# Causal linear attention block followed by a top-two mixture-of-experts layer

A Trainium2 kernel in raw Bass, and a series of changes to it. Each change is traced through the code, then its result is given.

The kernel runs one block of code per engine, and the blocks are ordered only by named semaphores. The first phase is a loop of `UNITS` units of `UB = 4` sequences: the vector engine takes statistics, the pool turns them into `rstd1` and `shift1`, the scalar engine normalizes and copies, and the tensor engine projects, scores and accumulates in PSUM. For each unit the router's two choices become row numbers, and the pool's `dispatch` scatters token rows to `by_expert` in DRAM with indirect DMAs. The second phase walks `TILES` tiles of rows: the sync engine loads a tile transposed, the tensor engine runs `gate_up` and `down` with weights split into high and low fp16 parts, and the scalar and vector engines form the hidden values. The pool scatters the results to `by_token`, and the sync engine loads them back and stores the final sum.

## The inputs

The reference program's inputs, by name, type and shape:

~~~text
x: float32 [32, 128, 128]
ctx_1024: float32 [32, 128, 128]
L0_xattn_Wq: float32 [128, 128]
L0_xattn_bq: float32 [128]
L0_xattn_Wk: float32 [128, 128]
L0_xattn_bk: float32 [128]
L0_xattn_Wv: float32 [128, 128]
L0_xattn_bv: float32 [128]
L0_xattn_Wo: float32 [128, 128]
L0_xattn_bo: float32 [128]
L0_ffn_conf_w: float32 [8, 128]
L0_ffn_conf_b: float32 [8]
L0_ffn_gate_w: float32 [8, 512, 128]
L0_ffn_up_w: float32 [8, 512, 128]
L0_ffn_down_w: float32 [8, 128, 512]
L0_ffn_wealth: float32 [8]
~~~

## The kernel

This version passes the check below. Parts that the changes do not touch are left out, as marked.

~~~python
from contextlib import ExitStack
import concourse.bass as bass
from concourse import mybir
ALU = mybir.AluOpType
ACT = mybir.ActivationFunctionType
AX_X = mybir.AxisListType.X
F32 = mybir.dt.float32
F16 = mybir.dt.float16
BF16 = mybir.dt.bfloat16
U32 = mybir.dt.uint32
I32 = mybir.dt.int32
P = 128
WSCALE = 64.0
EPS = 1e-5
def attention_moe_kernel(nc, x_tok, ctx_t, qk_pack, vo_pack, w_pack, out_tok):
    L, NB, D = x_tok.shape
    E, _, I3 = w_pack.shape
    I = I3 // 3
    H, HD = 16, D // 16
    UB = 4
    UNITS = NB // UB
    UT = UB * L
    CH = 64
    NCH = UB * L // CH
    RG = 4
    RJ = 2 * RG
    SPAN = L + CH
    IC = I // P
    HC = IC // 2
    TOP = 2
    NT = NB * L
    TB = 2
    TT = TB * P
    REGION = NT + TT
    ROW = D + 2
    BLOCKS = (NT * TOP + E * (P - 1)) // P
    SINGLES = E + 1
    PAIRS = -(-(BLOCKS - SINGLES) // TB)
    TILES = PAIRS + SINGLES
    FULL_UNITS = UNITS - 2
    FULL = (FULL_UNITS * UT * TOP - E * (TT - 1)) // TT
    LATER = TILES - FULL
    LATER_PAIRS = PAIRS - FULL
    SEGS = 2 * E
    FAR = 4.0 * NT
    assert L == P and D == P and E == UNITS and HD == 8 and L == 2 * CH
    with ExitStack() as ctx:
        def sb(name, shape, dt=F32):
            return ctx.enter_context(nc.sbuf_tensor(name, shape, dt))
        def sem(name):
            return ctx.enter_context(nc.semaphore(name))
# ... lines 52 to 86 left out
        Z = sb("Z", [P, UT])
# ... lines 88 to 151 left out
        W = 3 * IC * P
        w_hi = sb("w_hi", [P, E * W], F16)
        w_lo = sb("w_lo", [P, E * W], F16)
        METAS = 8
        row_meta = sb("row_meta", [P, METAS, TB, 2])
        row_number = row_meta[:].rearrange("p m s c -> p (m s c)").bitcast(U32).rearrange("p (m s c) -> p m s c", m=METAS, s=TB)
        xgT = sb("xgT", [P, 4, 2, TT], F16)
        silu = sb("silu", [P, 2, HC * TT])
        silu_warm = sb("silu_warm", [P, 1])
        hid = sb("hid", [P, 2, HC * TT])
        hid_hi = sb("hid_hi", [P, 2, 2, HC * TT], F16)
        hid_lo = Kexp[0][:].rearrange("p c j s -> p (c j s)").bitcast(F16)[:, 0:4 * HC * TT].rearrange("p (k q t) -> p k q t", k=2, q=2)
        y_sb = sb("y_sb", [P, 4, TB, P])
        def halves_of(held, n):
            dims = " ".join("abcd"[:len(held.shape) - 1])
            flat = held[:].rearrange(f"p {dims} -> p ({dims})").bitcast(F16)
# ... lines 168 to 174 left out
        BACK = UNITS // 2 * UB * TOP * P
        y_back = [w[:, 0:2 * BACK].bitcast(F32).rearrange("p (u b s d) -> p u b s d", u=UNITS // 2, b=UB, s=TOP)
                  for w in (w_hi, w_lo)]
        by_expert = nc.dram_tensor("by_expert", (E * REGION + TT, ROW), F32, kind="Internal").ap()
        by_expert_halves = by_expert.bitcast(F16)
        by_token = nc.dram_tensor("by_token", (NT * TOP, D), F32, kind="Internal").ap()
        low_banks = [ctx.enter_context(nc.psum_tensor(f"bank{i}", [P, 512], F32)) for i in range(2)]
        scores4 = ctx.enter_context(nc.psum_tensor("scores4", [P, RG, 512], F32))
        high_banks = [ctx.enter_context(nc.psum_tensor(f"bank{i}", [P, 512], F32)) for i in range(6, 8)]
# ... lines 184 to 269 left out
        FULL_TABLE = 11
        TABLE = 22
        ROWS_AT = 19
        N_EARLY = 12
        N_MADE = 32
        def units(engine, body):
            for u in range(UNITS):
                body(u, u % 2)
# ... lines 278 to 280 left out
        def size(i):
            return 1 if isinstance(i, int) and i >= PAIRS else TB
        def blocks(i):
            return TB * i if not isinstance(i, int) else TB * min(i, PAIRS) + max(0, i - PAIRS)
        def half_slot(i, q):
            return q if size(i) == TB else blocks(i) % 2
# ... lines 287 to 290 left out
        def at_least(i, n):
            return not isinstance(i, int) or i >= n
        def before_end(i, n=TILES):
            return not isinstance(i, int) or i < n
# ... lines 295 to 298 left out
        def tail_bank(u):
            return bank[4] if last(u) else bank[7]
        def first(u):
            return isinstance(u, int) and u == 0
        def last(u):
            return isinstance(u, int) and u == UNITS - 1
        @block.sync
        def _(sp):
# ... lines 307 to 335 left out
            def load_tile(i, k):
# ... lines 337 to 352 left out
                sp.dma_start_transpose(xgT[:, k, :, 0:size(i) * P], by_expert_halves[bass.ds(at, size(i) * P), 0:2 * D]).then_inc(xgT_loaded[k], 16)
                sp.dma_start(row_meta[:, i % METAS, 0:size(i)], by_expert[bass.ds(at, size(i) * P), D:D + 2].rearrange("(s p) r -> p s r", s=size(i))).then_inc(meta_loaded[i % METAS], 16)
            SINGLE_AT = FULL + 1
            def load_single(j):
# ... lines 357 to 360 left out
                held = single_w[j]
                sp.dma_start(held[:, 0:W1], w_hi[:, bass.ds(col, W1)]).then_inc(single_loaded[j], 16)
                sp.dma_start(held[:, W1:2 * W1], w_lo[:, bass.ds(col, W1)]).then_inc(single_loaded[j], 16)
            def load_step(i, k):
                load_tile(i, k)
# ... lines 366 to 369 left out
            for k in range(4):
                sp.wait_ge(y_stored[k], 16 * sum(size(i) for i in range(k, TILES, 4)))
            back = by_token.rearrange("(u b t s) d -> u t b s d", u=UNITS, b=UB, s=TOP)
            for u in range(UNITS):
                sp.dma_start(y_back[u % 2][:, u // 2], back[u]).then_inc(y_loaded[u], 16)
            for u in range(UNITS):
                sp.wait_ge(out_done, u + 1)
                sp.dma_start(out_tok[:, bass.ds(u * UB, UB), :], x_all[:, bass.ds(u * UB, UB), :]).then_inc(stored, 16)
            sp.wait_ge(stored, 16 * UNITS)
        @block.gpsimd
        def _(pool):
            n_made = [0]
            def made(ins):
                ins.then_inc(const_made, 1)
                n_made[0] += 1
                pool.wait_ge(const_made, n_made[0])
            def rstd(mv_done, mv, ve, nm, ve_done, rs, rs_done, shift, shift_done, u):
                pool.wait_ge(mv_done, UB * (u + 1))
                pool.tensor_tensor(nm[:], zero[:], mv[:, :, 0], ALU.subtract).then_inc(ve_done, 1)
                pool.tensor_tensor(ve[:], mv[:, :, 1], eps[:], ALU.add).then_inc(ve_done, 1)
                pool.wait_ge(ve_done, 2 * u + 2)
                pool.tensor_tensor(rs[:], ve[:], minus_half[:], ALU.pow).then_inc(rs_done, 1)
                pool.wait_ge(rs_done, u + 1)
                pool.tensor_tensor(shift[:], nm[:], rs[:], ALU.mult).then_inc(shift_done, 1)
            def front(u):
                rstd(mv1_done, mv1, ve1, nm1, ve1_done, rstd1, rstd1_done, shift1, shift1_done, u)
            def tail(u):
                rstd(mv2_done, mv2, ve2, nm2, ve2_done, rstd2, rstd2_done, shift2, shift2_done, u)
            def tail_weights(u, par):
                pool.wait_ge(vexp_act, u + 1)
                pool.tensor_tensor(vsum[:], vexp[:], ones[:, 0:UB], ALU.add).then_inc(vsum_done, 1)
                pool.wait_ge(vsum_done, u + 1)
                pool.tensor_tensor(wts[:], vsum[:], minus_one[:], ALU.pow).then_inc(wts_done, 1)
                pool.wait_ge(wts_done, u + 1)
                if u >= 2:
                    pool.wait_ge(dispatched[par], 16 * UB * TOP * (u // 2))
                pool.tensor_tensor(token_rows[par][:, :, 0, D], wts[:], per_scale[:], ALU.mult).then_inc(weights_done, 1)
                pool.wait_ge(weights_done, TOP * u + 1)
                pool.tensor_tensor(token_rows[par][:, :, 1, D], token_rows[par][:, :, 0, D], vexp[:], ALU.mult).then_inc(weights_done, 1)
            def tail_rows(u, par):
                pool.wait_ge(row_hi_done, u + 1)
                for s in range(TOP):
                    pool.tensor_tensor(row_halves[par][:, :, s, D:2 * D], x2hat[par][:], row_halves[par][:, :, s, 0:D], ALU.subtract).then_inc(row_lo_done, 1)
                if not first(u):
                    pool.wait_ge(id_next, u)
                pool.tensor_tensor(row_ids[par][:, :, :, D + 1], pair_id[:], unit_start[:], ALU.add).then_inc(row_id_done, 1)
            def dispatch(u, batches):
                if 0 in batches:
                    pool.wait_ge(row_lo_done, TOP * (u + 1))
                    pool.wait_ge(weights_done, TOP * (u + 1))
                    pool.wait_ge(rows_to_done, u + 1)
                    pool.wait_ge(row_id_done, u + 1)
                    pool.tensor_tensor(unit_start[:], unit_start[:], unit_ids[:], ALU.add).then_inc(id_next, 1)
                for b in batches:
                    for s in range(TOP):
                        pool.indirect_dma_start(by_expert, bass.IndirectOffsetOnAxis(ap=rows_to[u % 2][:, s, b:b + 1], axis=0),
                                                token_rows[u % 2][:, b, s, :], None).then_inc(dispatched[u % 2], 16)
            def body(u, par):
                if not last(u):
                    front(u + 1)
                else:
                    dispatch(u - 2, range(UB - 1))
                if not first(u):
                    tail(u - 1)
                if u >= 2 and not last(u):
                    dispatch(u - 2, range(UB - 1))
                if u >= 2:
                    dispatch(u - 2, range(UB - 1, UB))
                if not first(u):
                    tail_weights(u - 1, 1 - par)
                    tail_rows(u - 1, 1 - par)
            made(pool.memset(ones[:], 1.0))
            made(pool.affine_select(ident[:], ones[:], [[1, P]], ALU.is_equal, 0.0, base=0, channel_multiplier=-1))
            made(pool.memset(minus_half[:], -0.5))
            made(pool.memset(eps[:], EPS))
            made(pool.memset(minus_one[:], -1.0))
            made(pool.memset(per_scale[:], 1.0 / WSCALE))
# ... lines 447 to 470 left out
            made(pool.memset(unit_ids[:], TOP * UT))
            made(pool.memset(unit_start[:], 0))
            made(pool.memset(pad_row[:], 0.0))
            made(pool.memset(pad_row[:, D + 1:D + 2], FAR))
            made(pool.tensor_copy(pad_row[:, D + 1:D + 2].bitcast(U32), pad_row[:, D + 1:D + 2]))
            units(pool, body)
            dispatch(UNITS - 2, range(UB - 1))
            tail(UNITS - 1)
            dispatch(UNITS - 2, range(UB - 1, UB))
            def tile_step(i, k):
                pool.wait_ge(y_done, blocks(i + 1))
                for s in range(size(i)):
                    pool.indirect_dma_start(by_token, bass.IndirectOffsetOnAxis(ap=row_number[:, i % METAS, s, 1:2], axis=0),
                                            y_sb[:, k, s, :], None, bounds_check=NT * TOP - 1,
                                            oob_is_err=False).then_inc(y_stored[k], 16)
                if i == 3:
                    tail_rows(UNITS - 1, (UNITS - 1) % 2)
                if i == 4:
                    tail_weights(UNITS - 1, (UNITS - 1) % 2)
                if 5 <= i < 5 + UB:
                    dispatch(UNITS - 1, [i - 5])
            tiles(pool, tile_step)
        @block.scalar
        def _(act):
            def weights(u, par, m):
                act.wait_ge(w_loaded[par], 16 * (u // 2) + 16)
                act.activation(w_hi[:, bass.ds(u * (3 * I) + m * I, I)], w_raw[par][:, m, :], ACT.Copy, scale=WSCALE).then_inc(whi_done, 1)
            def norm(dst, u, rs, shift, done):
                for b in range(UB):
                    act.activation(dst[:, b, :], x_all[:, bass.ds(u * UB + b, 1), :].rearrange("p o d -> p (o d)"),
                                   ACT.Identity, bias=shift[:, b:b + 1], scale=rs[:, b:b + 1]).then_inc(done, 1)
            def front_norm(u):
                act.wait_ge(shift1_done, u + 1)
                if not first(u):
                    act.wait_ge(xT_ps, u)
                norm(xhat, u, rstd1, shift1, xhat_done)
            def tail_norm(u, par):
                act.wait_ge(shift2_done, u + 1)
                if u >= 2:
                    act.wait_ge(row_lo_done, TOP * (u - 1))
                norm(x2hat[par], u, rstd2, shift2, x2hat_done)
            def front_copy_x(u):
                act.wait_ge(xT_ps, u + 1)
                act.activation(xT[:], bank[0][:], ACT.Copy).then_inc(xT_copied, 1)
            def front_neg(u, m):
                ps, ready, bneg = ((bank[1], k_ps, bk_neg), (bank[0], q_ps, bq_neg))[m]
                act.wait_ge(ready, u + 1)
                act.activation(expn[:, m, :], ps[:], ACT.Relu, bias=bneg[:], scale=-1.0).then_inc(neg_done, 1)
            def front_exp(u, m):
                act.wait_ge(neg_done, 2 * u + m + 1)
                act.activation(expn[:, m, :], expn[:, m, :], ACT.Exp, scale=-1.0).then_inc(exp_done, 1)
            def front_keys(u, par, js):
                act.wait_ge(qk_done, 2 * u + 1)
                if not (isinstance(u, int) and u < 2):
                    act.wait_ge(scores_ps, UB * (u - 1))
                for j in js:
                    act.activation(Kexp[par][:, :, j, :], kT[:].rearrange("p (c s) -> p c s", s=CH), ACT.Copy,
                                   scale=headmask[:, j:j + 1]).then_inc(kexp_done, 1)
# ... lines 529 to 537 left out
            def tail_rows(u, par):
                act.wait_ge(x2hat_done, UB * (u + 1))
                if u >= 2:
                    act.wait_ge(dispatched[par], 16 * UB * TOP * (u // 2))
                act.activation(row_halves[par][:, :, :, 0:D], x2hat[par][:].unsqueeze(2).to_broadcast([P, UB, TOP, D]), ACT.Copy).then_inc(row_hi_done, 1)
            def tail_exp1(u):
                act.wait_ge(lg_ps, u + 1)
                act.activation(conf_e[:], tail_bank(u)[:, 0:UB * E].rearrange("p (b e) -> p b e", b=UB), ACT.Exp, scale=-1.0).then_inc(lg_exp, 1)
            def tail_exp2(u):
                act.wait_ge(vdiff_done, u + 1)
                if not first(u):
                    act.wait_ge(weights_done, TOP * u)
                act.activation(vexp[:], vdiff[:], ACT.Exp).then_inc(vexp_act, 1)
            def body(u, par):
                off_scores(u, 0)
                for m in range(3):
                    weights(u, par, m)
                if not last(u):
                    front_neg(u + 1, 0)
                    front_exp(u + 1, 0)
                    front_norm(u + 1)
                off_scores(u, 1)
                if not last(u):
                    front_keys(u + 1, 1 - par, range(2))
                    front_copy_x(u + 1)
                if not first(u):
                    tail_norm(u - 1, 1 - par)
                if not last(u):
                    front_neg(u + 1, 1)
                    front_exp(u + 1, 1)
                off_scores(u, 2)
                if not first(u):
                    tail_x2(u - 1, 1 - par)
                if not last(u):
                    front_keys(u + 1, 1 - par, range(2, 4))
                if not first(u):
                    tail_exp1(u - 1)
                off_scores(u, 3)
                if not first(u):
                    tail_exp2(u - 1)
                    tail_rows(u - 1, 1 - par)
            act.wait_ge(const_dve, 5)
            front_neg(0, 0)
            front_norm(0)
            front_exp(0, 0)
            front_copy_x(0)
            front_keys(0, 0, range(2))
            front_neg(0, 1)
            front_exp(0, 1)
            units(act, body)
            def results(i, kk):
                act.wait_ge(y_ps, i + 1)
                act.wait_ge(meta_loaded[i % METAS], 16 * (i // METAS) + 16)
                if at_least(i, 4):
                    act.wait_ge(y_stored[kk], stored_before(i))
                for s in range(size(i)):
                    act.activation(y_sb[:, kk, s, :], bank[6 + kk % 2][:, s * P:(s + 1) * P], ACT.Copy,
                                   scale=row_meta[:, i % METAS, s, 0:1]).then_inc(y_done, 1)
            def silu_of(i, q):
                step = blocks(i) + q
                act.wait_ge(gate_ps, step + 1)
                if at_least(i, 1):
                    act.wait_ge(hid_done, step - 1)
                slot = half_slot(i, q)
                act.activation(silu[:, slot, :], bank[slot], ACT.Silu, scale=1.0 / WSCALE).then_inc(silu_done, 1)
            def high(i, k, q):
                act.wait_ge(hid_done, blocks(i) + q + 1)
                if at_least(i, 2):
                    act.wait_ge(y_ps, i - 1)
                slot = half_slot(i, q)
                act.activation(hid_hi[:, k % 2, slot, :], hid[:, slot, :], ACT.Copy).then_inc(hi_done, 1)
            def tile_step(i, k):
                if before_end(i):
                    silu_of(i, 0)
                    if size(i) == TB:
                        silu_of(i, 1)
                        if i == 4:
                            tail_exp1(UNITS - 1)
                    high(i, k, 0)
                if at_least(i, 1):
                    results(i - 1, (k - 1) % 4)
                if before_end(i) and size(i) == TB:
                    high(i, k, 1)
                if i == 1:
                    tail_norm(UNITS - 1, (UNITS - 1) % 2)
                if i == 2:
                    tail_x2(UNITS - 1, (UNITS - 1) % 2)
                if i == 3:
                    tail_rows(UNITS - 1, (UNITS - 1) % 2)
# ... lines 627 to 631 left out
        def _(dve):
            def stats(u, st, st_done):
                for b in range(UB):
                    dve.bn_stats(st[:, b, :], x_all[:, bass.ds(u * UB + b, 1), :].rearrange("p o d -> p (o d)")).then_inc(st_done, 1)
            def aggregate(mv, st, mv_done):
                for b in range(UB):
# ... lines 638 to 640 left out
            def front_stats(u, par):
                dve.wait_ge(x_loaded[par], 16 * (u // 2) + 16)
                carry(0)
                stats(u, stats1, stats1_done)
            def front_aggregate(u):
                dve.wait_ge(stats1_done, UB * (u + 1))
                carry(1)
                aggregate(mv1, stats1, mv1_done)
# ... lines 649 to 652 left out
            def tail_aggregate(u):
                dve.wait_ge(stats2_done, UB * (u + 1))
                carry(3)
                aggregate(mv2, stats2, mv2_done)
            def elu_k(u, par):
                dve.wait_ge(exp_done, 2 * u + 1)
                dve.scalar_tensor_tensor(kT[:], bank[1][:], bk_one[:], expn[:, 0, :], ALU.add, ALU.max).then_inc(qk_done, 1)
            def elu_q(u, par):
                dve.wait_ge(exp_done, 2 * u + 2)
                dve.scalar_tensor_tensor(qT[par][:], bank[0][:], bq_one[:], expn[:, 1, :], ALU.add, ALU.max).then_inc(qk_done, 1)
            def front_v(u, par):
                for half in range(2):
                    dve.wait_ge(v_ps, 2 * u + half + 1)
                    for a in range(2):
                        rows = slice(a * CH, a * CH + CH)
                        cs = slice(half * NCH // 2, (half + 1) * NCH // 2)
                        src = value_bank(u, half)[rows, :].rearrange("p (c g a k) -> p c g a k", g=RJ, a=2, k=HD)[:, :, :, a, :]
                        dst = Vexp[par][rows, cs, :, a * HD:(a + 1) * HD]
                        bvv = bv_b[rows, :].rearrange("p (g a k) -> p g a k", g=RJ, a=2)[:, :, a, :]
                        dve.tensor_tensor(dst, src, bvv.unsqueeze(1).to_broadcast([CH, NCH // 2, RJ, HD]), ALU.add).then_inc(vexp_done, 1)
            def front_z(u, par):
                if not first(u):
                    dve.wait_ge(o_done, u)
                for b in range(UB):
                    cols = slice(b * L, (b + 1) * L)
                    dve.tensor_tensor_scan(Z[:, cols], ones[:], qT[par][:, cols], 0.0, ALU.mult, ALU.add).then_inc(z_done, 1)
                dve.wait_ge(z_done, UB * (u + 1))
                dve.reciprocal(Z[:], Z[:]).then_inc(rz_done, 1)
            def mask_scores(u, b):
                dve.wait_ge(off_done, UB * u + b + 1)
                if b >= 2 or not first(u):
                    dve.wait_ge(av_done, UB * u + b - 1)
                for at in (0, L):
                    dve.tensor_tensor(Pm[:, b % 2, :, at:at + CH].rearrange("p (r j) t -> p r j t", r=RG),
                                      score_groups[:, :, :, at:at + CH],
                                      causal[:].unsqueeze(1).unsqueeze(1).to_broadcast([P, RG, 2, CH]), ALU.mult).then_inc(diag_done, 1)
            def tail_o(u, par):
                dve.wait_ge(av_done, UB * (u + 1))
                dve.wait_ge(rz_done, u + 1)
                dve.tensor_tensor(oT[:], bank[6][:], Z[:], ALU.mult).then_inc(o_done, 1)
            def tail_x1(u):
                dve.wait_ge(ao_ps, u + 1)
                xu = x_all[:, bass.ds(u * UB, UB), :]
                dve.tensor_tensor(xu, tail_bank(u).rearrange("p (b d) -> p b d", b=UB), xu, ALU.add).then_inc(x1_done, 1)
            ROUTER = 10
            def tail_bids(u):
                step = [ROUTER * u]
                def done(ins, wait=True):
                    ins.then_inc(router, 1)
                    step[0] = step[0] + 1
                    if wait:
                        dve.wait_ge(router, step[0])
                dve.wait_ge(lg_exp, u + 1)
                done(dve.tensor_scalar(conf[:], conf_e[:], 1.0, None, ALU.add))
# ... lines 707 to 711 left out
                dve.wait_ge(top_done, UB * (u + 1))
                dve.tensor_tensor(vdiff[:], top[:, :, 1], top[:, :, 0], ALU.subtract).then_inc(vdiff_done, 1)
            def tail_choose(u):
                step = [ROUTER * u + 3]
                def done(ins, wait=True):
                    ins.then_inc(router, 1)
                    step[0] = step[0] + 1
                    if wait:
                        dve.wait_ge(router, step[0])
                for b in range(UB):
                    done(dve.max_index(topi[:, b, :], top[:, b, :], bids[:, b, :]), wait=(b == UB - 1))
                for s in range(TOP):
                    done(dve.tensor_tensor(hot[:, s], iota8[:].unsqueeze(1).to_broadcast([P, UB, E]),
                                           topi[:, :, s:s + 1].to_broadcast([P, UB, E]), ALU.is_equal), wait=(s == 1))
                done(dve.tensor_tensor(chosen[:], hot[:, 0], hot[:, 1], ALU.add))
            def tail_place(u):
                dve.wait_ge(rank_ps, u + 1)
                dve.tensor_tensor(rank[:], tail_bank(u)[:, 64:64 + UB * E].rearrange("p (b e) -> p b e", b=UB),
                                  region[:].unsqueeze(1).to_broadcast([P, UB, E]), ALU.add).then_inc(placing, 1)
                dve.tensor_reduce(chosen_sum[:], chosen[:].rearrange("p b e -> p e b"), AX_X, ALU.add).then_inc(placing, 1)
                dve.wait_ge(placing, 3 * u + 2)
                dve.tensor_tensor(place[:], hot[:], rank[:].unsqueeze(1).to_broadcast([P, TOP, UB, E]), ALU.mult).then_inc(placing, 1)
                dve.tensor_tensor(before[:], before[:], chosen_sum[:], ALU.add).then_inc(before_done, 1)
                dve.wait_ge(placing, 3 * u + 3)
                if u >= 2:
                    dve.wait_ge(dispatched[u % 2], 16 * UB * TOP * (u // 2))
                with nc.allow_low_precision(reason="a row's number is a whole number, exact in any of the types"):
                    dve.tensor_reduce(rows_to[u % 2][:], place[:], AX_X, ALU.add).then_inc(rows_to_done, 1)
            def weights(u, par, m):
                dve.wait_ge(whi_done, 3 * u + m + 1)
                cols = bass.ds(u * (3 * I) + m * I, I)
                dve.scalar_tensor_tensor(w_lo[:, cols], w_raw[par][:, m, :], WSCALE, w_hi[:, cols], ALU.mult, ALU.subtract).then_inc(wlo_done, 1)
            n_full = [0]
            def full_entry(ins):
                ins.then_inc(full_table, 1)
                n_full[0] += 1
                dve.wait_ge(full_table, n_full[0])
# ... lines 749 to 765 left out
            n_table = [0]
            def entry(ins):
                ins.then_inc(table, 1)
                n_table[0] += 1
# ... lines 770 to 803 left out
            def body(u, par):
                if not first(u):
                    tail_o(u - 1, 1 - par)
                if last(u):
                    full_segments()
                if first(u):
                    mask_scores(u, 0)
                elif not last(u):
                    front_stats(u + 1, 1 - par)
                    front_aggregate(u + 1)
                if not last(u):
                    front_v(u + 1, 1 - par)
                if not first(u):
                    mask_scores(u, 0)
                if last(u):
                    full_tiles()
                if not first(u):
                    tail_x1(u - 1)
                    tail_stats(u - 1)
                    tail_aggregate(u - 1)
                if not last(u):
                    elu_k(u + 1, 1 - par)
                mask_scores(u, 1)
                front_z(u, par)
                mask_scores(u, 2)
                if not last(u):
                    elu_q(u + 1, 1 - par)
                for m in range(3):
                    weights(u, par, m)
                if not first(u):
                    tail_bids(u - 1)
                    tail_choose(u - 1)
                mask_scores(u, 3)
                if not first(u):
                    tail_place(u - 1)
            def first_keys(js):
                dve.wait_ge(qk_done, 1)
                for j in js:
                    dve.tensor_scalar(Kexp[0][:, :, j, :], kT[:].rearrange("p (c s) -> p c s", s=CH), headmask[:, j:j + 1], None,
                                      ALU.mult).then_inc(kexp_done, 1)
            dve.memset(Vexp[0][:], 0.0)
            front_stats(0, 0)
            front_aggregate(0)
            dve.wait_ge(qk_loaded, 16)
            for b_c, b_n, b_1 in ((bk_c, bk_neg, bk_one), (bq_c, bq_neg, bq_one)):
                dve.tensor_scalar(b_n[:], b_c, -1.0, None, ALU.mult).then_inc(const_dve, 1)
                dve.tensor_scalar(b_1[:], b_c, 1.0, None, ALU.add).then_inc(const_dve, 1)
            dve.wait_ge(const_made, N_EARLY)
            dve.tensor_reduce(headmask[:], headsel[:].rearrange("p r j -> p j r"), AX_X, ALU.add).then_inc(const_dve, 1)
            dve.memset(Vexp[1][:], 0.0)
            dve.wait_ge(const_dve, 5)
            elu_k(0, 0)
            first_keys(range(2, 4))
            front_stats(1, 1)
            front_aggregate(1)
            elu_q(0, 0)
            dve.wait_ge(const_loaded, 16)
            front_v(0, 0)
            dve.wait_ge(const_made, N_MADE)
            units(dve, body)
            tail_o(UNITS - 1, (UNITS - 1) % 2)
            def hidden(i, k, q):
                step, slot = blocks(i) + q, half_slot(i, q)
                dve.wait_ge(silu_done, step + 1)
                dve.wait_ge(up_ps, step + 1)
                if at_least(i, 1):
                    dve.wait_ge(lo_done, step - 1)
                dve.scalar_tensor_tensor(hid[:, slot, :], bank[2 + slot], 1.0 / WSCALE, silu[:, slot, :],
                                         ALU.mult, ALU.mult).then_inc(hid_done, 1)
            def low(i, k, q):
                slot = half_slot(i, q)
                dve.wait_ge(hi_done, blocks(i) + q + 1)
                dve.tensor_tensor(hid_lo[:, k % 2, slot, :], hid[:, slot, :], hid_hi[:, k % 2, slot, :], ALU.subtract).then_inc(lo_done, 1)
            def tile_step(i, k):
                hidden(i, k, 0)
# ... lines 879 to 911 left out
        def _(pe):
            def front_transpose_x(u):
                pe.wait_ge(xhat_done, UB * (u + 1))
                if not first(u):
                    pe.wait_ge(vexp_done, 4 * u + 4)
                for b in range(UB):
                    ins = pe.transpose(bank[0][:, b * L:(b + 1) * L], xhat[:, b, :], ident[:])
                ins.then_inc(xT_ps, 1)
            def front_project_k(u, par):
                if u < 2:
                    pe.wait_ge(ctx_loaded[par], 16)
                else:
                    pe.wait_ge(vexp_done, 4 * u + 2)
                pe.matmul(bank[1], Wk_s, cT[par][:], start=True, stop=True).then_inc(k_ps, 1)
            def front_project_q(u):
                pe.wait_ge(xT_copied, u + 1)
                pe.matmul(bank[0], Wq_s, xT[:], start=True, stop=True).then_inc(q_ps, 1)
            def front_values(u, par, half):
                pe.wait_ge(ctx_loaded[par], 16 * (u // 2) + 16)
                if u == 1 and half == 0:
                    pe.wait_ge(vexp_done, 2)
                elif not first(u):
                    pe.wait_ge(qk_done, 2 * u - 1 + half)
                for c in range(half * NCH // 2, (half + 1) * NCH // 2):
                    ps = value_bank(u, half)[:, (c % 4) * P:(c % 4 + 1) * P]
                    for a in range(2):
                        ins = pe.matmul(ps[a * CH:(a + 1) * CH, :], cT[par][:, c, :], Wv_s, start=True, stop=True)
                ins.then_inc(v_ps, 1)
            def scores(u, par, b):
                if b == 0:
                    pe.wait_ge(kexp_done, 4 * (u + 1))
                    pe.wait_ge(qk_done, 2 * (u + 1))
                if b >= 1 or not first(u):
                    pe.wait_ge(diag_done, 2 * (UB * u + b))
                for j in range(2):
                    for h in range(2):
                        c = 2 * b + h
                        at, n = (0, L) if h == 0 else (L, CH)
                        for r in range(RG):
                            rows = slice(32 * r, 32 * r + 32)
                            ins = pe.matmul(scores4[:, r, j * SPAN + at:j * SPAN + at + n], Kexp[par][rows, c, 2 * j:2 * j + 2, :],
                                            qT[par][rows, c * CH:c * CH + n], start=(j == 0 and h == 0), stop=True, skip_group_check=True)
                ins.then_inc(scores_ps, 1)
            def values(u, par, b):
                if b == 0:
                    pe.wait_ge(vexp_done, 4 * (u + 1))
                    if not first(u):
                        pe.wait_ge(o_done, u)
                pe.wait_ge(diag_done, 2 * (UB * u + b + 1))
                for h in range(2):
                    c = 2 * b + h
                    at, n = (0, L) if h == 0 else (L, CH)
                    for j in range(2):
                        for r in range(RG):
                            ins = pe.matmul(bank[6][32 * r:32 * r + 32, c * CH:c * CH + n], Vexp[par][:, c, 2 * r:2 * r + 2, :].rearrange("p g k -> p (g k)")[:, 16 * j:16 * j + 32],
                                            Pm[:, b % 2, 2 * r + j, at:at + n],
                                            start=(b == 0 and h == 0 and j == 0), stop=(h == 1 and j == 1), skip_group_check=True)
                ins.then_inc(av_done, 1)
# ... lines 970 to 993 left out
            def tail_rank(u):
# ... lines 995 to 1002 left out
                pe.matmul(ps.rearrange("p (b e) -> p b e", b=UB), ones_b[:], before[:].unsqueeze(1).to_broadcast([P, UB, E]),
                          start=False, stop=True, skip_group_check=True).then_inc(rank_ps, 1)
            def body(u, par):
                if last(u):
                    full_count()
                if not first(u):
                    tail_out(u - 1)
                if not last(u):
                    front_project_k(u + 1, 1 - par)
                if first(u):
                    front_values(1, 1, 0)
                    front_values(1, 1, 1)
                scores(u, par, 1)
                values(u, par, 0)
                if not last(u):
                    front_transpose_x(u + 1)
                    front_project_q(u + 1)
                scores(u, par, 2)
                if not first(u):
                    tail_x2(u - 1, 1 - par)
                values(u, par, 1)
                if u < UNITS - 2:
                    front_values(u + 2, par, 0)
                if not first(u):
                    tail_logits(u - 1)
                scores(u, par, 3)
                values(u, par, 2)
                if not first(u):
                    tail_rank(u - 1)
                if u < UNITS - 2:
                    front_values(u + 2, par, 1)
                values(u, par, 3)
                if not last(u):
                    scores(u + 1, 1 - par, 0)
            pe.wait_ge(qk_loaded, 16)
            front_project_k(0, 0)
            pe.wait_ge(const_loaded, 16)
            front_values(0, 0, 0)
            pe.wait_ge(const_made, 2)
            front_transpose_x(0)
            front_project_q(0)
            front_values(0, 0, 1)
            scores(0, 0, 0)
            pe.wait_ge(const_dve, 5)
            pe.wait_ge(const_made, N_MADE)
            units(pe, body)
            def all_count():
                pe.wait_ge(before_done, UNITS)
                pe.matmul(tail_bank(UNITS - 1)[:, 96:96 + E], ones_b[:], before[:], start=True, stop=True).then_inc(count_ps, 1)
            def weights_of(i, col, at):
                if i < PAIRS:
                    return w_hi[:, bass.ds(col + at, P)], w_lo[:, bass.ds(col + at, P)]
                held = single_w[i - PAIRS]
                return held[:, at:at + P], held[:, W1 + at:W1 + at + P]
            def gate_up(i, k, col):
                if i >= PAIRS:
                    pe.wait_ge(single_loaded[i - PAIRS], 32)
                pe.wait_ge(xgT_loaded[k], 16 * (i // 4) + 16)
                n = size(i) * P
                per = IC // size(i)
                x_hi, x_lo = xgT[:, k, 0, 0:n], xgT[:, k, 1, 0:n]
                for q in range(size(i)):
                    slot = half_slot(i, q)
                    if at_least(i, 1):
                        pe.wait_ge(hid_done, blocks(i) + q - 1)
                    for m, ready in ((0, gate_ps), (1, up_ps)):
                        for c in range(per):
                            ps = bank[2 * m + slot][:, c * n:(c + 1) * n]
                            high, low = weights_of(i, col, m * I + (q * per + c) * P)
                            pe.matmul(ps, high, x_hi, start=(c == 0), stop=False, skip_group_check=True)
                            pe.matmul(ps, high, x_lo, start=False, stop=False, skip_group_check=True)
                            ins = pe.matmul(ps, low, x_hi, start=False, stop=True, skip_group_check=True)
                        ins.then_inc(ready, 1)
            def down(i, k, col):
                pe.wait_ge(lo_done, blocks(i + 1))
                if i == 1:
                    pe.wait_ge(rows_to_done, UNITS - 1)
                if at_least(i, 2):
                    pe.wait_ge(y_done, blocks(i - 1))
                n = size(i) * P
                per = IC // size(i)
                for c in range(IC):
                    high, low = weights_of(i, col, 2 * I + c * P)
                    slot = half_slot(i, c // per)
                    for s in range(size(i)):
                        ps = bank[6 + k % 2][:, s * P:(s + 1) * P]
                        h = slice((c % per) * n + s * P, (c % per) * n + (s + 1) * P)
                        pe.matmul(ps, hid_hi[:, k % 2, slot, h], high, start=(c == 0 and s == 0), stop=False, skip_group_check=True)
                        pe.matmul(ps, hid_hi[:, k % 2, slot, h], low, start=False, stop=False, skip_group_check=True)
                        ins = pe.matmul(ps, hid_lo[:, k % 2, slot, h], high, start=False, stop=(c == IC - 1), skip_group_check=True)
                ins.then_inc(y_ps, 1)
            def load_cols(i, n):
                _, cols = nc.values_load_multi_w_load_instructions(
                    cols_at[0:1, bass.ds(i, n + 1)], engines=(mybir.EngineType.PE,), min_val=0, max_val=(E - 1) * 3 * I,
                    skip_runtime_bounds_check_because="the table holds min(column, (E - 1) * 3 * I)")
                return cols
            def tile_steps(i, n):
                cols = load_cols(i, n)
                for j in range(n):
                    k = j % 4
                    gate_up(i + j, k, cols[1 + j])
                    if i + j == 0:
                        tail_out(UNITS - 1)
                    if i + j == 6:
                        tail_rank(UNITS - 1)
                    if at_least(i + j, 1):
                        down(i + j - 1, (k - 1) % 4, cols[j])
                    if i + j == 2:
                        tail_x2(UNITS - 1, (UNITS - 1) % 2)
                    if i + j == 3:
                        tail_logits(UNITS - 1)
                    if i + j == 7:
                        all_count()
                return cols[n]
            def single_step(i, col):
                gate_up(i, i % 4, None)
                down(i - 1, (i - 1) % 4, col)
            TURN = 8
            assert FULL % TURN == 0
            pe.wait_ge(wlo_done, 3 * E)
            pe.wait_ge(full_table, FULL_TABLE)
            col = None
            for i in range(0, PAIRS, TURN):
                if i == FULL:
                    pe.wait_ge(table, TABLE)
                col = tile_steps(i, min(TURN, PAIRS - i))
            for i in range(PAIRS, TILES):
                single_step(i, col)
            down(TILES - 1, (TILES - 1) % 4, None)
def kernel(**inputs):
    import numpy as _np
    import concourse.bacc as _bacc
    from concourse import mybir as _mybir
    from concourse.bass_utils import run_bass_kernel_spmd as _run
    g = {name: _np.asarray(a) for name, a in inputs.items()}
    n, length, width = g["x"].shape
    half = length // 2
    def rows(name):
        return _np.broadcast_to(g[name][None, :], (width, g[name].shape[0]))
    down = g["L0_ffn_down_w"]
# ... lines 1143 to 1154 left out
    for name, a in layout.items():
        a = _np.ascontiguousarray(a)
        arrays[f"in_{name}_dram"] = a
        args.append(nc.dram_tensor(f"in_{name}_dram", a.shape, _mybir.dt.from_np(a.dtype), kind="ExternalInput").ap())
    args.append(nc.dram_tensor("out_dram", (length, n, width), _mybir.dt.float32, kind="ExternalOutput").ap())
# ... lines 1160 to 1163 left out
~~~

## The check

Each version is built for the chip and then run in the instruction-level simulator with its race detector on. The run must end, and the outputs must be finite and agree with the reference within bounds. A version can fail by a data race (a PSUM bank conflict among them), a semaphore race, a deadlock, NaN or inf, wrong values, a read of memory that it has not written, or a refusal by the build. The simulator fills memory that was never written with NaN and refuses most reads of bytes that still belong to an earlier tile.

## Change 1, to the kernel above

~~~diff
--- before.py
+++ after.py
@@ -158,6 +158,7 @@
         xgT = sb("xgT", [P, 4, 2, TT], F16)
         silu = sb("silu", [P, 2, HC * TT])
         silu_warm = sb("silu_warm", [P, 1])
+        exp_warm = sb("exp_warm", [P, 1])
         hid = sb("hid", [P, 2, HC * TT])
         hid_hi = sb("hid_hi", [P, 2, 2, HC * TT], F16)
         hid_lo = Kexp[0][:].rearrange("p c j s -> p (c j s)").bitcast(F16)[:, 0:4 * HC * TT].rearrange("p (k q t) -> p k q t", k=2, q=2)
@@ -427,7 +428,9 @@
             def body(u, par):
                 if not last(u):
                     front(u + 1)
-                else:
+                if u >= 2:
+                    tail_rows(u - 2, par)
+                if last(u):
                     dispatch(u - 2, range(UB - 1))
                 if not first(u):
                     tail(u - 1)
@@ -437,7 +440,6 @@
                     dispatch(u - 2, range(UB - 1, UB))
                 if not first(u):
                     tail_weights(u - 1, 1 - par)
-                    tail_rows(u - 1, 1 - par)
             made(pool.memset(ones[:], 1.0))
             made(pool.affine_select(ident[:], ones[:], [[1, P]], ALU.is_equal, 0.0, base=0, channel_multiplier=-1))
             made(pool.memset(minus_half[:], -0.5))
@@ -474,6 +476,7 @@
             made(pool.memset(pad_row[:, D + 1:D + 2], FAR))
             made(pool.tensor_copy(pad_row[:, D + 1:D + 2].bitcast(U32), pad_row[:, D + 1:D + 2]))
             units(pool, body)
+            tail_rows(UNITS - 2, (UNITS - 2) % 2)
             dispatch(UNITS - 2, range(UB - 1))
             tail(UNITS - 1)
             dispatch(UNITS - 2, range(UB - 1, UB))
@@ -483,7 +486,7 @@
                     pool.indirect_dma_start(by_token, bass.IndirectOffsetOnAxis(ap=row_number[:, i % METAS, s, 1:2], axis=0),
                                             y_sb[:, k, s, :], None, bounds_check=NT * TOP - 1,
                                             oob_is_err=False).then_inc(y_stored[k], 16)
-                if i == 3:
+                if i == 2:
                     tail_rows(UNITS - 1, (UNITS - 1) % 2)
                 if i == 4:
                     tail_weights(UNITS - 1, (UNITS - 1) % 2)
@@ -576,14 +579,16 @@
                 if not first(u):
                     tail_exp2(u - 1)
                     tail_rows(u - 1, 1 - par)
+            act.wait_ge(const_made, 1)
+            act.activation(exp_warm[:], ones[:, 0:1], ACT.Exp)
+            front_norm(0)
             act.wait_ge(const_dve, 5)
             front_neg(0, 0)
-            front_norm(0)
+            front_copy_x(0)
             front_exp(0, 0)
-            front_copy_x(0)
-            front_keys(0, 0, range(2))
             front_neg(0, 1)
             front_exp(0, 1)
+            front_keys(0, 0, range(1))
             units(act, body)
             def results(i, kk):
                 act.wait_ge(y_ps, i + 1)
@@ -852,10 +857,11 @@
             dve.tensor_reduce(headmask[:], headsel[:].rearrange("p r j -> p j r"), AX_X, ALU.add).then_inc(const_dve, 1)
             dve.memset(Vexp[1][:], 0.0)
             dve.wait_ge(const_dve, 5)
-            elu_k(0, 0)
-            first_keys(range(2, 4))
+            dve.wait_ge(shift1_done, 1)
             front_stats(1, 1)
             front_aggregate(1)
+            elu_k(0, 0)
+            first_keys(range(1, 4))
             elu_q(0, 0)
             dve.wait_ge(const_loaded, 16)
             front_v(0, 0)
@@ -1034,11 +1040,13 @@
                 values(u, par, 3)
                 if not last(u):
                     scores(u + 1, 1 - par, 0)
+            pe.wait_ge(const_made, 2)
+            for _ in range(8):
+                pe.matmul(bank[5][:, 0:P], ident[:], ident[:], start=True, stop=True)
             pe.wait_ge(qk_loaded, 16)
             front_project_k(0, 0)
             pe.wait_ge(const_loaded, 16)
             front_values(0, 0, 0)
-            pe.wait_ge(const_made, 2)
             front_transpose_x(0)
             front_project_q(0)
             front_values(0, 0, 1)
~~~

The change reorders the first unit's startup on the scalar, vector and tensor engines, adds warm-up instructions, and moves the pool's tail_rows calls to just ahead of the matching dispatch. Two things are to be checked: whether each tail_rows raises row_lo_done and row_id_done before the dispatch that waits on them, and whether rstd1 and shift1 keep unit 0's values until front_norm(0) has read them.

Each `tail_rows(u, par)` raises `row_lo_done` twice and `row_id_done` once, and `dispatch(u, ...)` with batch 0 waits for 2(u + 1) and u + 1. `body` calls `tail_rows(u - 2, par)` above every call that dispatches unit u - 2. Unit `UNITS - 2` has its call directly above its dispatch, and the last unit is served at `i == 2` against `5 <= i`. Every count is reached, so this place holds.

The four activations of `front_norm(0)` start at `shift1_done` 1 and read `rstd1` and `shift1`. The next writer is `front(1)`, the pool's first call in `body(0)`, which waits for `mv1_done` 8 and the pool's own `ve1_done` 4. In the kernel, `mv1_done` 8 lay behind `elu_k(0, 0)`, hence behind an `exp_done` raised after the norms on a queue that the Trainium skill's PSUM page calls strict FIFO.

Now `front_aggregate(1)` stands above `elu_k(0, 0)`, behind `dve.wait_ge(shift1_done, 1)`. The pool raises that count, and it releases `front_norm(0)` too. No printed wait on this path is raised by the scalar engine, so the pool's `rs[:]` write to `rstd1` is unordered against reads of it, and `shift1` follows.

Verdict: it fails with a data race.

Result: the version failed with a data race.

~~~text
RaceCondition: Single-core race (core 0)
WRITE(rstd1) without proper synchronization with prior op READ(rstd1) which is Activation instruction #2, but this WRITE is only synchronized with Activation instructions through #0.
Prior Instruction I-2093 : ACT Activation wait:S[shift1_done]>=1 out=[dt.float32@xhat_set:[[512, 128], [1, 128]]] in=[dt.float32@x_all_set:[[4096, 128], [1, 128]], dt.float32@shift1_set:[[4, 128], [1, 1]], dt.float32@rstd1_set:[[4, 128], [1, 1]], 0] func=ActivationFunctionType.Identity  update:S[xhat_done]++1
Current Instruction I-1393 :  PL TensorTensor wait:S[ve1_done]>=4 out=[dt.float32@rstd1_set:[[4, 128], [1, 4]]] in=[dt.float32@ve1_set:[[4, 128], [1, 4]], dt.float32@minus_half_set:[[4, 128], [1, 4]]] op=AluOpType.pow  update:S[rstd1_done]++1
~~~

## Change 2, to the kernel above

~~~diff
--- before.py
+++ after.py
@@ -158,6 +158,7 @@
         xgT = sb("xgT", [P, 4, 2, TT], F16)
         silu = sb("silu", [P, 2, HC * TT])
         silu_warm = sb("silu_warm", [P, 1])
+        exp_warm = sb("exp_warm", [P, 1])
         hid = sb("hid", [P, 2, HC * TT])
         hid_hi = sb("hid_hi", [P, 2, 2, HC * TT], F16)
         hid_lo = Kexp[0][:].rearrange("p c j s -> p (c j s)").bitcast(F16)[:, 0:4 * HC * TT].rearrange("p (k q t) -> p k q t", k=2, q=2)
@@ -392,6 +393,8 @@
                 pool.wait_ge(rs_done, u + 1)
                 pool.tensor_tensor(shift[:], nm[:], rs[:], ALU.mult).then_inc(shift_done, 1)
             def front(u):
+                if u == 1:
+                    pool.wait_ge(xhat_done, UB)
                 rstd(mv1_done, mv1, ve1, nm1, ve1_done, rstd1, rstd1_done, shift1, shift1_done, u)
             def tail(u):
                 rstd(mv2_done, mv2, ve2, nm2, ve2_done, rstd2, rstd2_done, shift2, shift2_done, u)
@@ -427,7 +430,9 @@
             def body(u, par):
                 if not last(u):
                     front(u + 1)
-                else:
+                if u >= 2:
+                    tail_rows(u - 2, par)
+                if last(u):
                     dispatch(u - 2, range(UB - 1))
                 if not first(u):
                     tail(u - 1)
@@ -437,7 +442,6 @@
                     dispatch(u - 2, range(UB - 1, UB))
                 if not first(u):
                     tail_weights(u - 1, 1 - par)
-                    tail_rows(u - 1, 1 - par)
             made(pool.memset(ones[:], 1.0))
             made(pool.affine_select(ident[:], ones[:], [[1, P]], ALU.is_equal, 0.0, base=0, channel_multiplier=-1))
             made(pool.memset(minus_half[:], -0.5))
@@ -474,6 +478,7 @@
             made(pool.memset(pad_row[:, D + 1:D + 2], FAR))
             made(pool.tensor_copy(pad_row[:, D + 1:D + 2].bitcast(U32), pad_row[:, D + 1:D + 2]))
             units(pool, body)
+            tail_rows(UNITS - 2, (UNITS - 2) % 2)
             dispatch(UNITS - 2, range(UB - 1))
             tail(UNITS - 1)
             dispatch(UNITS - 2, range(UB - 1, UB))
@@ -483,7 +488,7 @@
                     pool.indirect_dma_start(by_token, bass.IndirectOffsetOnAxis(ap=row_number[:, i % METAS, s, 1:2], axis=0),
                                             y_sb[:, k, s, :], None, bounds_check=NT * TOP - 1,
                                             oob_is_err=False).then_inc(y_stored[k], 16)
-                if i == 3:
+                if i == 2:
                     tail_rows(UNITS - 1, (UNITS - 1) % 2)
                 if i == 4:
                     tail_weights(UNITS - 1, (UNITS - 1) % 2)
@@ -576,14 +581,16 @@
                 if not first(u):
                     tail_exp2(u - 1)
                     tail_rows(u - 1, 1 - par)
+            act.wait_ge(const_made, 1)
+            act.activation(exp_warm[:], ones[:, 0:1], ACT.Exp)
+            front_norm(0)
             act.wait_ge(const_dve, 5)
             front_neg(0, 0)
-            front_norm(0)
+            front_copy_x(0)
             front_exp(0, 0)
-            front_copy_x(0)
-            front_keys(0, 0, range(2))
             front_neg(0, 1)
             front_exp(0, 1)
+            front_keys(0, 0, range(1))
             units(act, body)
             def results(i, kk):
                 act.wait_ge(y_ps, i + 1)
@@ -852,10 +859,11 @@
             dve.tensor_reduce(headmask[:], headsel[:].rearrange("p r j -> p j r"), AX_X, ALU.add).then_inc(const_dve, 1)
             dve.memset(Vexp[1][:], 0.0)
             dve.wait_ge(const_dve, 5)
-            elu_k(0, 0)
-            first_keys(range(2, 4))
+            dve.wait_ge(shift1_done, 1)
             front_stats(1, 1)
             front_aggregate(1)
+            elu_k(0, 0)
+            first_keys(range(1, 4))
             elu_q(0, 0)
             dve.wait_ge(const_loaded, 16)
             front_v(0, 0)
@@ -1034,11 +1042,13 @@
                 values(u, par, 3)
                 if not last(u):
                     scores(u + 1, 1 - par, 0)
+            pe.wait_ge(const_made, 2)
+            for _ in range(8):
+                pe.matmul(bank[5][:, 0:P], ident[:], ident[:], start=True, stop=True)
             pe.wait_ge(qk_loaded, 16)
             front_project_k(0, 0)
             pe.wait_ge(const_loaded, 16)
             front_values(0, 0, 0)
-            pe.wait_ge(const_made, 2)
             front_transpose_x(0)
             front_project_q(0)
             front_values(0, 0, 1)
~~~

The change reorders the first unit's startup, adds warm-up instructions, moves the pool's tail_rows calls to just ahead of the matching dispatch, and adds a wait on xhat_done in front(1). Two things are to be checked: whether front_norm(0) has read rstd1 and shift1 before front(1) writes them, and whether each dispatch finds its row_lo_done and row_id_done counts reached by earlier tail_rows calls.

The four activations of `front_norm(0)` read `rstd1` and `shift1`, and each raises `xhat_done` by 1 on completion. `front(1)` now begins with `pool.wait_ge(xhat_done, UB)`, a wait for 4. `front_norm(1)` needs `shift1_done` 2, which only `front(1)` raises, so the 4 can come from unit 0 alone and all its reads are over. For unit 2, `mv1_done` 12 lies behind `elu_q(1, 1)`, whose `exp_done` 4 follows `front_norm(1)` on the strict FIFO queue of the Trainium skill's PSUM page; later units repeat this chain.

Each `tail_rows(u)` adds 2 to `row_lo_done` and 1 to `row_id_done`. It stands above `dispatch(u)` in `body(u + 2)`, after the loop for `UNITS - 2`, and at `i == 2` against `i == 5` for the last unit. Its own `id_next` wait for u is met, since dispatches 0 to u - 1 come earlier. Its write to `row_ids` follows `row_hi_done`, which the scalar engine raises after waiting on `dispatched[par]`.

The keys still total four: `range(1)` on the scalar engine and `range(1, 4)` on the vector engine give `kexp_done` 4.

Verdict: it passes the check.

Result: the version passed the check.

## Change 3, on top of change 2

~~~diff
--- before.py
+++ after.py
@@ -393,8 +393,6 @@
                 pool.wait_ge(rs_done, u + 1)
                 pool.tensor_tensor(shift[:], nm[:], rs[:], ALU.mult).then_inc(shift_done, 1)
             def front(u):
-                if u == 1:
-                    pool.wait_ge(xhat_done, UB)
                 rstd(mv1_done, mv1, ve1, nm1, ve1_done, rstd1, rstd1_done, shift1, shift1_done, u)
             def tail(u):
                 rstd(mv2_done, mv2, ve2, nm2, ve2_done, rstd2, rstd2_done, shift2, shift2_done, u)
@@ -430,9 +428,7 @@
             def body(u, par):
                 if not last(u):
                     front(u + 1)
-                if u >= 2:
-                    tail_rows(u - 2, par)
-                if last(u):
+                else:
                     dispatch(u - 2, range(UB - 1))
                 if not first(u):
                     tail(u - 1)
~~~

The change removes the pool's wait on xhat_done in front(1) and the tail_rows(u - 2, par) call in its body, and puts the last unit's early dispatch under else. Two things are to be checked: whether front_norm(0) has finished reading rstd1 and shift1 before front(1) writes them, and whether row_lo_done and row_id_done reach the counts that every dispatch waits for.

`front_norm(0)` waits for `shift1_done` 1, then issues four activations that read `rstd1` and `shift1` and raise `xhat_done` to 4. With the wait on `xhat_done` gone, `front(1)` has only `mv1_done` 8 and the pool's own `ve1_done` 4 before `rs[:]` is written. In the version it starts from, the vector engine runs `front_stats(1, 1)` and `front_aggregate(1)` after `dve.wait_ge(shift1_done, 1)` and before `elu_k(0, 0)`, the first wait on `exp_done`. The pool raises `shift1_done`, and the same count starts `front_norm(0)`. So `mv1_done` reaches 8 with no printed wait on a scalar-engine count, and the write to `rstd1` races with the norm's reads of it.

`row_lo_done` and `row_id_done` are raised only by the pool's `tail_rows`. After the deletion it is called for units `UNITS - 2` and `UNITS - 1` alone, both below `units(pool, body)`. `dispatch(0, ...)` in `body(2)` waits for `row_lo_done` 2 with the count at 0, so the pool would park there for good.

That second fault is met later: `front(1)` is the first call of `body(0)`, two bodies earlier in the same stream, so the race on `rstd1` comes first.

Verdict: it fails with a data race.

Result: the version failed with a data race.

~~~text
RaceCondition: Single-core race (core 0)
WRITE(rstd1) without proper synchronization with prior op READ(rstd1) which is Activation instruction #2, but this WRITE is only synchronized with Activation instructions through #0.
Prior Instruction I-2064 : ACT Activation wait:S[shift1_done]>=1 out=[dt.float32@xhat_set:[[512, 128], [1, 128]]] in=[dt.float32@x_all_set:[[4096, 128], [1, 128]], dt.float32@shift1_set:[[4, 128], [1, 1]], dt.float32@rstd1_set:[[4, 128], [1, 1]], 0] func=ActivationFunctionType.Identity  update:S[xhat_done]++1
Current Instruction I-1393 :  PL TensorTensor wait:S[ve1_done]>=4 out=[dt.float32@rstd1_set:[[4, 128], [1, 4]]] in=[dt.float32@ve1_set:[[4, 128], [1, 4]], dt.float32@minus_half_set:[[4, 128], [1, 4]]] op=AluOpType.pow  update:S[rstd1_done]++1
~~~
